# A change to a kernel

A Trainium2 kernel in raw Bass. Each change is traced through the code before it is run; then its result is given, and at the end why.

## The inputs

From the reference program:

~~~python
kernel_name = 'mk_vit_tower_postln_d1_tok_img768_r4_305197'
~~~

The reference program's inputs, by name, type and shape:

~~~text
x: float32 [32, 3, 96, 96]
L0_tok_W_proj: float32 [768, 192]
L0_tok_ln1_g: float32 [768]
L0_tok_ln1_b: float32 [768]
L0_tok_ln2_g: float32 [192]
L0_tok_ln2_b: float32 [192]
L0_attn_W_qkv: float32 [192, 576]
L0_attn_W_proj: float32 [192, 192]
L0_attn_b_proj: float32 [192]
L0_attn_temp: float32 [8, 1, 1]
L0_ffn_slot_params: float32 [192, 8, 4]
L0_ffn_scale: float32 []
L0_ffn_W_down: float32 [8, 192, 24]
L0_ffn_b_down: float32 [8, 24]
L0_ffn_W_up: float32 [8, 24, 192]
L0_ffn_b_up: float32 [8, 192]
~~~

## The kernel

This version passes the check below. Parts that the changes do not touch are left out, as marked.

~~~python
from contextlib import ExitStack
import numpy as np
import concourse.bass as bass
from concourse import mybir
F32 = mybir.dt.float32
ACT = mybir.ActivationFunctionType
ALU = mybir.AluOpType
AX = mybir.AxisListType
B, CH, IMG, PATCH = 32, 3, 96, 16
SIDE = IMG // PATCH
TOK = SIDE * SIDE
NTOK = B * TOK
D = 192
HEADS, DH = 8, D // 8
PD = CH * PATCH * PATCH
KC = PD // 128
GI = 3
NG = (B + GI - 1) // GI
F = D // 2
NE, NP = 8, 4
SL = NE * NP
HID = D // 8
HB = ((0, 4), (4, 8), (8, NG))
NEG = -1.0e30
EPS_TOK, EPS_LN, EPS_L2 = 1e-6, 1e-5, 1e-6
def images(g):
    return min(GI, B - g * GI)
def tokens(g):
    return images(g) * TOK
def build(nc, x, x_t, w_tok, ln1_g, ln1_b, ln2_g, ln2_b, g2col, b2col, w_qkv, w_proj, b_proj, temp, slots, scale,
          w_down, b_down, w_up, b_up, ident_h, imgsel_h, negmask_h, pads_h, out):
    ctx = ExitStack()
    with ctx:
        def sb(name, shape):
            return ctx.enter_context(nc.sbuf_tensor(name, shape, F32))
        def sem(name):
            return ctx.enter_context(nc.semaphore(name))
        ident = sb("ident", [128, 128])
        imgsel = sb("imgsel", [128, GI])
# ... lines 40 to 50 left out
        g2row = sb("g2row", [128, D])
# ... lines 52 to 60 left out
        spn = sb("spn", [F, 2, NP])
        spe = sb("spe", [F, 2, NP])
# ... lines 63 to 69 left out
        phalf = sb("phalf", [128, 8])
        NB = 4
# ... lines 72 to 76 left out
        y1 = sb("y1", [128, NB, D])
        xT = sb("xT", [128, KC * NTOK])
        st2 = sb("st2", [128, 2, 6])
# ... lines 80 to 103 stand in the diff
        yT = sb("yT", [F, NY, 2, GI, TOK])
        st3 = sb("st3", [128, 2, 6])
# ... lines 106 to 123 left out
        cT = sb("cT", [GI * SL, NG, GI * TOK])
        xt = sb("xt", [F, 2, B, NE, NP])
        hb = sb("hb", [128, 2, B, NE, NP])
        NQ = 3
        yt = sb("yt", [GI * SL, NQ, D])
        z2 = sb("z2", [128, NQ, D])
        st4 = sb("st4", [128, 2, 6])
        mv4 = sb("mv4", [128, NG, 2])
        var4 = sb("var4", [128, NG])
        rstd4 = sb("rstd4", [128, NG])
# ... lines 134 to 176 stand in the diff
        ln1_in = sem("ln1_in")
        wtok_in = sem("wtok_in")
# ... lines 179 to 182 left out
        attn_in = sem("attn_in")
        slots_in = sem("slots_in")
        experts_in = sem("experts_in")
        out_done = [sem(f"out_done{i}") for i in range(NQ)]
        cleared = sem("cleared")
        wqk_ready = sem("wqk_ready")
        wv_ready = sem("wv_ready")
        rowsum_ready = sem("rowsum_ready")
        sp_sq = sem("sp_sq")
        sp_sum = sem("sp_sum")
        sp_root = sem("sp_root")
# ... lines 194 to 196 left out
        sp_ready = sem("sp_ready")
# ... lines 198 to 207 left out
        y1_ready = sem("y1_ready")
# ... lines 209 to 214 left out
        htp_ready = sem("htp_ready")
        hT_ready = sem("hT_ready")
        rmul_ready = sem("rmul_ready")
# ... lines 218 to 220 left out
        qk_ready = sem("qk_ready")
        nrmp_ready = sem("nrmp_ready")
        nsq_ready = sem("nsq_ready")
# ... lines 224 to 235 stand in the diff
        yp_ready = sem("yp_ready")
        rden_ready = sem("rden_ready")
        y_ready = sem("y_ready")
        prp_ready = sem("prp_ready")
        z_ready = sem("z_ready")
# ... lines 241 to 248 left out
        xnT_ready = sem("xnT_ready")
        lgp_ready = sem("lgp_ready")
        lm_ready = sem("lm_ready")
# ... lines 252 to 255 left out
        eD_ready = sem("eD_ready")
        rD_ready = sem("rD_ready")
        eD_scaled = sem("eD_scaled")
        dcp_ready = sem("dcp_ready")
        dm_ready = sem("dm_ready")
        cT_ready = sem("cT_ready")
        xtlp_ready = sem("xtlp_ready")
        xt_ready = sem("xt_ready")
        hp_ready = sem("hp_ready")
        hb_ready = sem("hb_ready")
# ... lines 266 to 323 left out
        def _(pe):
            def offset():
                pe.wait_ge(ln1_in, 32)
                pe.wait_ge(wtok_in, 16)
                for kc in range(KC):
                    mm = pe.matmul(bwp(), b1[:, kc:kc + 1].broadcast_to([128, 128]), wt[:, kc, :],
                                   start=kc == 0, stop=kc == KC - 1)
                mm.then_inc(bwp_ready, 1)
            def column_means():
                pe.wait_ge(share_set, 1)
                for kc in range(KC):
                    pe.wait_ge(wg_ready, kc + 1)
                    mm = pe.matmul(csp(), share[:, :], wg[:, kc, :], start=kc == 0, stop=kc == KC - 1)
                mm.then_inc(csp_ready, 1)
            def token(g):
# ... lines 339 to 363 stand in the diff
                                   start=f == 0, stop=f == 1)
                mm.then_inc(qkp_ready, 1)
            def norms(g):
                pe.wait_ge(sq_ready, g + 1)
                if g >= 1:
                    pe.wait_ge(nsq_ready, g)
                for j in range(2):
                    for m in range(2):
                        mm = pe.matmul(nrmp(g)[:, 2 * j + m, :],
                                       sq[0:tokens(g), g % 2, j, 4 * m:4 * m + 4, :].rearrange("p h d -> p (h d)"),
                                       imgsel[0:tokens(g), 0:images(g)], start=True, stop=True)
                mm.then_inc(nrmp_ready, 1)
# ... lines 376 to 387 stand in the diff
                if g >= 1:
                    pe.wait_ge(v_ready, g)
                for m in range(2):
                    for f in range(2):
                        mm = pe.matmul(vp(g)[:, m, :], wv[:, f, 4 * m:4 * m + 4, :].rearrange("p h d -> p (h d)"),
                                       hT[:, f, t0:t0 + tokens(g)], start=f == 0, stop=f == 1)
                mm.then_inc(vp_ready, 1)
            def mix(g):
# ... lines 396 to 402 stand in the diff
                                       vT[:, m, g * GI + i, :], start=True, stop=True)
# ... lines 404 to 419 stand in the diff
                mm.then_inc(xntp_ready, 1)
# ... lines 421 to 427 stand in the diff
                                   start=f == 0, stop=f == 1)
# ... lines 429 to 451 stand in the diff
                mm.then_inc(xtlp_ready, 1)
            def hidden(b):
                i0, i1 = HB[b][0] * GI, min(B, HB[b][1] * GI)
                pe.wait_ge(xt_ready, HB[b][1])
                if b >= 2:
                    pe.wait_ge(hb_ready, b - 1)
                for n in range(NE):
                    j = n % 4
                    for f in range(2):
                        mm = pe.matmul(hp(b, i1 - i0)[32 * j:32 * j + HID, n // 4, :, :], wd[:, f, n, :],
                                       xt[:, f, i0:i1, n, :], start=f == 0, stop=f == 1,
                                       tile_position=(0, 32 * j))
                mm.then_inc(hp_ready, 1)
            def slot_out(g):
                i0, ni = g * GI, images(g)
                pe.wait_ge(hb_ready, 1 + sum(g >= e for _, e in HB[:-1]))
                if g >= 2:
                    pe.wait_ge(yt_ready, g - 1)
                for e in range(2):
                    mm = pe.matmul(ytp(g), hb[:, e, i0:i0 + ni, :, :].rearrange("p i n q -> p (i n q)"),
                                   wu[:, e, :], start=e == 0, stop=e == 1)
                mm.then_inc(ytp_ready, 1)
# ... lines 474 to 479 stand in the diff
                          start=True, stop=True).then_inc(yop_ready, 1)
# ... lines 481 to 487 stand in the diff
                if g >= 2:
                    turn_h(g - 2)
# ... lines 490 to 549 stand in the diff
                dve.wait_ge(ln1_in, 32)
                dve.wait_ge(wtok_in, 16)
                for kc in range(KC):
                    dve.tensor_scalar(wg[:, kc, :], wt[:, kc, :], g1[:, kc:kc + 1], None,
                                      ALU.mult).then_inc(wg_ready, 1)
# ... lines 555 to 571 left out
            def ln2_stats(g):
# ... lines 573 to 577 left out
                dve.scalar_tensor_tensor(y1[0:n, g % NB, :], tokp(g), rstd1[0:n, g:g + 1], bw[0:n, :],
                                         ALU.mult, ALU.add).then_inc(y1_ready, 1)
                dve.wait_ge(y1_ready, g + 1)
                if g >= 2:
                    dve.wait_ge(mv2_ready, g - 1)
                dve.bn_stats(st2[0:n, g % 2, :], y1[0:n, g % NB, :]).then_inc(st2_ready, 1)
                dve.wait_ge(st2_ready, g + 1)
                dve.bn_aggr(mv2[0:n, g, :], st2[0:n, g % 2, :]).then_inc(mv2_ready, 1)
# ... lines 586 to 595 stand in the diff
                for f in range(2):
                    dve.tensor_copy(wqk[:, f, :, :, :],
                                    wraw[:, f, :, :, 0:2].rearrange("p h d j -> p j h d")).then_inc(wqk_ready, 1)
                dve.wait_ge(cleared, 8)
                for f in range(2):
                    dve.tensor_copy(wv[:, f, :, 0:DH], wraw[:, f, :, :, 2]).then_inc(wv_ready, 1)
            def slot_weights():
                dve.wait_ge(slots_in, 32)
                dve.tensor_tensor(spsq[:, :, :, :], spraw[:, :, :, :], spraw[:, :, :, :],
                                  ALU.mult).then_inc(sp_sq, 1)
                dve.wait_ge(sp_sq, 1)
                dve.tensor_reduce(spn[:, :, :], spsq[:, :, :, :].rearrange("p f n q -> p f q n"),
                                  AX.X, ALU.add).then_inc(sp_sum, 1)
                dve.wait_ge(sp_root, 1)
                dve.tensor_scalar(spn[:, :, :], spe[:, :, :], EPS_L2, None, ALU.add).then_inc(sp_eps, 1)
                dve.wait_ge(sp_eps, 1)
                dve.reciprocal(spe[:, :, :], spn[:, :, :]).then_inc(sp_inv, 1)
                dve.wait_ge(sp_inv, 1)
                for f in range(2):
                    ins = dve.tensor_tensor(spsq[:, f, :, :], spraw[:, f, :, :],
                                            spe[:, f, :].unsqueeze(1).broadcast_to([F, NE, NP]), ALU.mult)
                ins.then_inc(sp_scaled, 1)
                dve.wait_ge(sp_scaled, 1)
                for i in range(GI):
                    ins = dve.tensor_scalar(sp3[:, :, i, :, :].rearrange("p f n q -> p f (n q)"),
                                            spsq[:, :, :, :].rearrange("p f n q -> p f (n q)"),
                                            scl[:, 0:1], None, ALU.mult)
                ins.then_inc(sp_ready, 1)
            def norm_sums(g):
# ... lines 625 to 670 stand in the diff
                if g >= NY:
                    dve.wait_ge(prp_ready, g - NY + 1)
                dve.reciprocal(rden[:, g % NY, :, 0:ni], yp(g)[:, :, 0:ni, TOK]).then_inc(rden_ready, 1)
                dve.wait_ge(rden_ready, g + 1)
                dve.tensor_tensor(yT[:, g % NY, :, 0:ni, :], yp(g)[:, :, 0:ni, 0:TOK],
                                  rden[:, g % NY, :, 0:ni].unsqueeze(3).broadcast_to([F, 2, ni, TOK]),
                                  ALU.mult).then_inc(y_ready, 1)
            def residual(g):
                n = tokens(g)
                dve.wait_ge(prp_ready, g + 1)
                dve.wait_ge(r_ready, g + 1)
                dve.tensor_tensor(z[0:n, g, :], prp(g), z[0:n, g, :], ALU.add).then_inc(z_ready, 1)
                dve.wait_ge(z_ready, g + 1)
                dve.bn_stats(st3[0:n, g % 2, :], z[0:n, g, :]).then_inc(st3_ready, 1)
                dve.wait_ge(st3_ready, g + 1)
                dve.bn_aggr(mv3[0:n, g, :], st3[0:n, g % 2, :]).then_inc(mv3_ready, 1)
# ... lines 687 to 708 left out
            def max_d(g):
                s = images(g) * SL
                dve.wait_ge(ltp_ready, g + 1)
                if g >= NX:
                    dve.wait_ge(eD_ready, g - NX + 1)
                dve.tensor_reduce(mD[0:s, g % NX:g % NX + 1], ltp(g), AX.X, ALU.max,
                                  negate=True).then_inc(mD_ready, 1)
            def scale_d(g):
                n, s = tokens(g), images(g) * SL
                dve.wait_ge(eD_ready, g + 1)
                dve.wait_ge(eC_ready, g + 1)
                dve.reciprocal(rC[0:n, g:g + 1], sC[0:n, g:g + 1])
                dve.reciprocal(rD[0:s, g:g + 1], sD[0:s, g:g + 1]).then_inc(rD_ready, 1)
                dve.wait_ge(rD_ready, g + 1)
                dve.tensor_scalar(eD[0:s, g % NX, 0:n], eD[0:s, g % NX, 0:n], rD[0:s, g:g + 1], None,
                                  ALU.mult).then_inc(eD_scaled, 1)
            def take_d(g):
                n, s = tokens(g), images(g) * SL
                dve.wait_ge(dcp_ready, g + 1)
# ... lines 728 to 739 stand in the diff
                if g >= NQ:
                    dve.wait_ge(yop_ready, g - NQ + 1)
                dve.tensor_tensor(yt[0:s, g % NQ, :], ytp(g), bu[0:s, :], ALU.add).then_inc(yt_ready, 1)
            def last_residual(g):
# ... lines 744 to 751 left out
            def last_norm(g):
                n = tokens(g)
                dve.wait_ge(rstd4_ready, g + 1)
                if g >= NQ:
                    dve.wait_ge(out_done[g % NQ], 16 * (g // NQ))
                dve.tensor_scalar(o4[0:n, g % NQ, :], z2[0:n, g % NQ, :], mv4[0:n, g, 0:1],
                                  rstd4[0:n, g:g + 1], ALU.subtract, ALU.mult).then_inc(o4_ready, 1)
            token_weights()
            x_stats(0)
            for s in range(NG + 1):
                if s + 1 < NG:
                    x_stats(s + 1)
                if s < NG:
# ... lines 765 to 805 stand in the diff
                t0 = g * GI * TOK
                act.wait_ge(htp_ready, g + 1)
                for f in range(2):
                    ins = act.activation(hT[:, f, t0:t0 + tokens(g)], htp(g)[:, f, :], ACT.Identity,
                                         bias=b2[:, f:f + 1], scale=g2[:, f:f + 1])
                ins.then_inc(hT_ready, 1)
            def take_qk(g):
                n, ni = tokens(g), images(g)
# ... lines 814 to 816 left out
                if g >= NK:
                    act.wait_ge(gramp_ready, g - NK + 1)
# ... lines 819 to 829 stand in the diff
                act.activation(vT[:, :, i0:i0 + ni, 0:TOK], vp(g).rearrange("p m (i n) -> p m i n", i=ni),
                               ACT.Copy).then_inc(v_ready, 1)
            def exp_e(g):
# ... lines 833 to 841 stand in the diff
                    act.wait_ge(lgp_ready, g - NX + 1)
                act.activation(xnT[:, g % NX, :, 0:tokens(g)], xntp(g), ACT.Copy).then_inc(xnT_ready, 1)
            def exp_c(g):
                n, s = tokens(g), images(g) * SL
                act.wait_ge(mC_ready, g + 1)
                if g >= NX:
                    act.wait_ge(dcp_ready, g - NX + 1)
                act.activation(eC[0:n, g % NX, 0:s], lm[0:n, g % NX, 0:s], ACT.Exp,
                               bias=mC[0:n, g % NX:g % NX + 1], accum_out=sC[0:n, g:g + 1]).then_inc(eC_ready, 1)
            def exp_d(g):
                n, s = tokens(g), images(g) * SL
# ... lines 853 to 858 stand in the diff
                for n in range(NE):
                    r = slice(32 * (n % 4), 32 * (n % 4) + HID)
                    ins = act.activation(hb[r, n // 4, i0:i1, n, :], hp(b, i1 - i0)[r, n // 4, :, :],
# ... lines 862 to 890 stand in the diff
            pool.memset(mhalf[:, :], -0.5).then_inc(cleared, 1)
            pool.memset(phalf[:, :], 0.5)
# ... lines 893 to 900 stand in the diff
            pool.memset(hb[:, :, :, :, :], 0.0).then_inc(cleared, 1)
            pool.wait_ge(cleared, 8)
# ... lines 903 to 910 left out
            def ln2_root(g):
                n = tokens(g)
                pool.wait_ge(mv2_ready, g + 1)
                pool.tensor_scalar(var2[0:n, g:g + 1], mv2[0:n, g, 1:2], EPS_TOK, None,
                                   ALU.add).then_inc(var2_ready, 1)
                pool.wait_ge(var2_ready, g + 1)
                pool.tensor_tensor(rstd2[0:n, g:g + 1], var2[0:n, g:g + 1], mhalf[0:n, 0:1],
                                   ALU.pow).then_inc(rstd2_ready, 1)
# ... lines 919 to 925 stand in the diff
                ni = images(g)
                pool.wait_ge(nsq_ready, g + 1)
                pool.tensor_tensor(rn[:, g, :, 0:ni], nsq[:, g, :, 0:ni],
                                   mhalf[:, :].rearrange("p (j i) -> p j i", j=4)[:, :, 0:ni],
                                   ALU.pow).then_inc(rn_ready, 1)
                pool.wait_ge(rn_ready, g + 1)
                pool.tensor_tensor(rqt[:, g, :, 0:ni], rn[:, g, 0:2, 0:ni],
                                   tempc[:, :].unsqueeze(2).broadcast_to([128, 2, ni]),
                                   ALU.mult).then_inc(rqt_ready, 1)
            def ln3_root(g):
# ... lines 936 to 944 left out
            def ln4_root(g):
# ... lines 946 to 950 left out
                pool.tensor_tensor(rstd4[0:n, g:g + 1], var4[0:n, g:g + 1], mhalf[0:n, 0:1],
                                   ALU.pow).then_inc(rstd4_ready, 1)
            ln1_root(0)
            for g in range(NG):
# ... lines 955 to 976 stand in the diff
    token = np.arange(128) // TOK
    imgsel = (token[:, None] == np.arange(GI)[None, :]).astype(np.float32)
    slot = np.arange(GI * SL) // SL
    negmask = np.where(token[:, None] == slot[None, :], 0.0, NEG).astype(np.float32)
    unused = (np.arange(128) % 32 >= DH).astype(np.float32)
    pads = np.stack([unused, unused * np.float32(NEG)], axis=1).astype(np.float32)
    return {"ident": np.eye(128, dtype=np.float32), "imgsel": imgsel, "negmask": negmask, "pads": pads}
# ... lines 984 to 1021 left out
~~~

## The check

Each version is built for the chip and then run in the instruction-level simulator with its race detector on. The run must end, and the outputs must be finite and agree with the reference within bounds. A version can fail by a data race, a semaphore race, a deadlock, NaN or inf, wrong values, a read of memory that it has not written, or a refusal by the build. The simulator fills memory that was never written with NaN and refuses most reads of bytes that still belong to an earlier tile. The race detector takes semaphore waits and drains, with what follows from them, as order. Queue order serves between TensorE's matmuls and transposes, except in the row-tile case below; on another engine it does not order a compute instruction's write after an earlier compute instruction's read, whatever the distance. It also counts as data races, when nothing orders them, two engines on one PSUM bank and 32-partition quadrant, reads included; two matmuls from different row tiles of one tiling mode into one bank and quadrant; and two Pool instructions in which different Q7 cores both read or both write the same 16 partitions, the cores being counted from each operand's start partition. A wait on an engine's compute instruction covers its earlier compute instructions. Most reads of SBUF or PSUM bytes last written under another tensor's name are refused, padding included.

## Change 1, to the kernel above

~~~diff
--- before.py
+++ after.py
@@ -80,24 +80,23 @@
         mv2 = sb("mv2", [128, NG, 2])
         var2 = sb("var2", [128, NG])
         rstd2 = sb("rstd2", [128, NG])
-        NN = 4
-        n2 = sb("n2", [128, NN, D])
         z = sb("z", [128, NG, D])
         hT = sb("hT", [F, 2, NTOK])
         NK = 3
-        kp = sb("kp", [128, NK, HEADS, 32])
-        qm = sb("qm", [128, NK, GI, D])
+        qp = sb("qp", [128, NK, HEADS, 32])
+        km = sb("km", [128, NK, GI, D])
         sq = sb("sq", [128, 2, 2, HEADS, 32])
         nsq = sb("nsq", [128, NG, 4, GI])
         rn = sb("rn", [128, NG, 4, GI])
         rqt = sb("rqt", [128, NG, 2, GI])
         NS = 4
-        e1 = sb("e1", [128, NS, 2, GI, 32])
-        e2 = sb("e2", [128, NS, 2, GI, 32])
+        rkb = sb("rkb", [128, 2, 2, GI, 32])
+        sc = sb("sc", [128, 2, 2, GI, DH])
+        e2 = sb("e2", [128, NS, 2, GI, DH])
         mx = sb("mx", [128, NS, 2, GI])
         pr = sb("pr", [128, NS, 2, GI, 32])
-        PTW = 3 * DH + 32
-        pt = sb("pt", [128, NS, 2 * GI, PTW])
+        pc = sb("pc", [128, 2, 2 * GI, 32])
+        pt = sb("pt", [128, NS, 2 * GI, F])
         vT = sb("vT", [128, 2, B, TOK + 1])
         NY = 3
         rden = sb("rden", [F, NY, 2, GI])
@@ -134,43 +133,43 @@
         o4 = sb("o4", [128, NQ, D])
         ps = ctx.enter_context(nc.psum_tensor("ps", [128, 8, 512], F32))
         def csp():
-            return ps[:, 4, 0:D]
+            return ps[:, 0, 0:D]
         def bwp():
-            return ps[:, 5, 0:D]
+            return ps[:, 1, 0:D]
         def tokp(g):
-            return ps[0:tokens(g), g % 4, 0:D]
+            return ps[0:tokens(g), 6 + g % 2, 0:D]
         def htp(g):
-            return ps[0:F, 6 + g % 2, 0:2 * GI * TOK].rearrange("p (f n) -> p f n", f=2)[:, :, 0:tokens(g)]
+            return ps[0:F, 5, 0:2 * GI * TOK].rearrange("p (f n) -> p f n", f=2)[:, :, 0:tokens(g)]
         def qkp(g):
-            return ps[0:tokens(g), g % 2, 0:2 * D]
+            return ps[0:tokens(g), 0, 0:2 * D]
+        def vp(g):
+            return ps[:, 1, 0:2 * GI * TOK].rearrange("p (m n) -> p m n", m=2)[:, :, 0:tokens(g)]
         def nrmp(g):
             return ps[:, 2, 0:4 * GI].rearrange("p (j i) -> p j i", j=4)[:, :, 0:images(g)]
         def gramp(g):
-            return ps[:, 3:5, 0:GI * F].rearrange("p b (i c) -> p b i c", i=GI)
-        def vp(g):
-            return ps[:, 5, 0:2 * GI * TOK].rearrange("p (m n) -> p m n", m=2)[:, :, 0:tokens(g)]
+            return ps[:, 3, 0:2 * GI * DH].rearrange("p (m i e) -> p m i e", m=2, i=GI)[:, :, 0:images(g), :]
         def yp(g):
-            return ps[0:F, 6, 0:2 * GI * (TOK + 1)].rearrange("p (m i n) -> p m i n", m=2, i=GI)
+            return ps[0:F, 4, 0:2 * GI * (TOK + 1)].rearrange("p (m i n) -> p m i n", m=2, i=GI)
         def prp(g):
-            return ps[0:tokens(g), 7, 0:D]
+            return ps[0:tokens(g), 4, 0:D]
         def xntp(g):
-            return ps[0:F, g % 2, 0:2 * GI * TOK].rearrange("p (f n) -> p f n", f=2)[:, :, 0:tokens(g)]
+            return ps[0:F, 5, 0:2 * GI * TOK].rearrange("p (f n) -> p f n", f=2)[:, :, 0:tokens(g)]
         def lgp(g):
-            return ps[0:tokens(g), 2, 0:images(g) * SL]
+            return ps[0:tokens(g), 6, 0:images(g) * SL]
         def ltp(g):
-            return ps[0:images(g) * SL, 3, 0:tokens(g)]
+            return ps[0:images(g) * SL, 6, 0:tokens(g)]
         def dp(g):
-            return ps[0:tokens(g), 4 + g % 2, 0:images(g) * SL]
+            return ps[0:tokens(g), 7, 0:images(g) * SL]
         def cp(g):
-            return ps[0:images(g) * SL, 4 + g % 2, 128:128 + tokens(g)]
+            return ps[0:images(g) * SL, 7, 128:128 + tokens(g)]
         def xtlp(g):
-            return ps[0:F, 6 + g % 2, 0:2 * GI * SL].rearrange("p (f s) -> p f s", f=2)[:, :, 0:images(g) * SL]
+            return ps[0:F, 7, 0:2 * GI * SL].rearrange("p (f s) -> p f s", f=2)[:, :, 0:images(g) * SL]
         def hp(b, ni):
             return ps[:, b % 2, 0:2 * ni * NP].rearrange("p (e i s) -> p e i s", e=2, i=ni)
         def ytp(g):
             return ps[0:images(g) * SL, 2 + g % 2, 0:D]
         def yop(g):
-            return ps[0:tokens(g), 4 + g % 2, 0:D]
+            return ps[0:tokens(g), (4, 1)[g % 2], 0:D]
         x_in = [sem(f"x_in{g}") for g in range(NG)]
         xT_in = [sem(f"xT_in{g}") for g in range(NG)]
         ident_in = sem("ident_in")
@@ -224,12 +223,13 @@
         rn_ready = sem("rn_ready")
         rqt_ready = sem("rqt_ready")
         gramp_ready = sem("gramp_ready")
-        e1_ready = sem("e1_ready")
-        e1_turned = sem("e1_turned")
+        rkb_ready = sem("rkb_ready")
+        sc_ready = sem("sc_ready")
         e2_scaled = sem("e2_scaled")
         mx_ready = sem("mx_ready")
         e2_ready = sem("e2_ready")
         pr_ready = sem("pr_ready")
+        pc_ready = sem("pc_ready")
         pt_ready = sem("pt_ready")
         vp_ready = sem("vp_ready")
         v_ready = sem("v_ready")
@@ -339,25 +339,25 @@
                 n = tokens(g)
                 o = g * GI * TOK * KC
                 pe.wait_ge(xT_in[g], 16)
-                if g >= 4:
-                    pe.wait_ge(y1_ready, g - 3)
+                if g >= 2:
+                    pe.wait_ge(y1_ready, g - 1)
                 for kc in range(KC):
                     mm = pe.matmul(tokp(g), xT[:, o + kc * n:o + (kc + 1) * n], wc[:, kc, :],
                                    start=kc == 0, stop=kc == KC - 1)
                 mm.then_inc(tokp_ready, 1)
             def turn_h(g):
                 pe.wait_ge(n_ready, g + 1)
-                if g >= 2:
-                    pe.wait_ge(hT_ready, g - 1)
+                if g >= 1:
+                    pe.wait_ge(hT_ready, g)
                 for f in range(2):
-                    mm = pe.transpose(htp(g)[:, f, :], n2[0:tokens(g), g % NN, f * F:(f + 1) * F],
+                    mm = pe.transpose(htp(g)[:, f, :], z[0:tokens(g), g, f * F:(f + 1) * F],
                                       ident[0:tokens(g), 0:tokens(g)])
                 mm.then_inc(htp_ready, 1)
             def qk(g):
                 t0 = g * GI * TOK
                 pe.wait_ge(hT_ready, g + 1)
-                if g >= 2:
-                    pe.wait_ge(qk_ready, g - 1)
+                if g >= 1:
+                    pe.wait_ge(qk_ready, g)
                 for f in range(2):
                     mm = pe.matmul(qkp(g), hT[:, f, t0:t0 + tokens(g)],
                                    wqk[:, f, :, :, :].rearrange("p j h d -> p (j h d)"),
@@ -376,12 +376,13 @@
             def gram(g):
                 pe.wait_ge(qk_ready, g + 1)
                 if g >= 1:
-                    pe.wait_ge(e1_ready, g)
+                    pe.wait_ge(e2_scaled, g)
                 for m in range(2):
-                    mm = pe.matmul(gramp(g)[:, m, 0:images(g), :],
-                                   kp[0:tokens(g), g % NK, 4 * m:4 * m + 4, :].rearrange("p h d -> p (h d)"),
-                                   qm[0:tokens(g), g % NK, 0:images(g), m * F:(m + 1) * F],
-                                   start=True, stop=True)
+                    for j in range(4):
+                        h = 4 * m + j
+                        mm = pe.matmul(gramp(g)[32 * j:32 * j + 32, m, :, :], qp[0:tokens(g), g % NK, h, :],
+                                       km[0:tokens(g), g % NK, 0:images(g), DH * h:DH * h + DH],
+                                       start=True, stop=True, tile_position=(0, 32 * j))
                 mm.then_inc(gramp_ready, 1)
             def values(g):
                 t0 = g * GI * TOK
@@ -396,7 +397,7 @@
                 pe.wait_ge(pt_ready, g + 1)
                 pe.wait_ge(v_ready, g + 1)
                 if g >= 1:
-                    pe.wait_ge(y_ready, g)
+                    pe.wait_ge(z_ready, g)
                 for m in range(2):
                     for i in range(images(g)):
                         mm = pe.matmul(yp(g)[:, m, i, :], pt[:, g % NS, GI * m + i, 0:F],
@@ -404,16 +405,14 @@
                 mm.then_inc(yp_ready, 1)
             def project(g):
                 pe.wait_ge(y_ready, g + 1)
-                if g >= 1:
-                    pe.wait_ge(z_ready, g)
                 for m in range(2):
                     mm = pe.matmul(prp(g), yT[:, g % NY, m, 0:images(g), :].rearrange("p i n -> p (i n)"),
                                    wp[:, m, :], start=m == 0, stop=m == 1)
                 mm.then_inc(prp_ready, 1)
             def turn_xn(g):
                 pe.wait_ge(xn_ready, g + 1)
-                if g >= 2:
-                    pe.wait_ge(xnT_ready, g - 1)
+                if g >= 1:
+                    pe.wait_ge(xnT_ready, g)
                 for f in range(2):
                     mm = pe.transpose(xntp(g)[:, f, :], xn[0:tokens(g), g, f * F:(f + 1) * F],
                                       ident[0:tokens(g), 0:tokens(g)])
@@ -421,7 +420,7 @@
             def logits(g):
                 pe.wait_ge(xnT_ready, g + 1)
                 if g >= 1:
-                    pe.wait_ge(lm_ready, g)
+                    pe.wait_ge(eD_ready, g)
                 for f in range(2):
                     mm = pe.matmul(lgp(g), xnT[:, g % NX, f, 0:tokens(g)],
                                    sp3[:, f, 0:images(g), :, :].rearrange("p i n q -> p (i n q)"),
@@ -429,23 +428,19 @@
                 mm.then_inc(lgp_ready, 1)
             def turn_l(g):
                 pe.wait_ge(lm_ready, g + 1)
-                if g >= 1:
-                    pe.wait_ge(eD_ready, g)
                 pe.transpose(ltp(g), lm[0:tokens(g), g % NX, 0:images(g) * SL],
                              ident[0:tokens(g), 0:tokens(g)]).then_inc(ltp_ready, 1)
             def turn_dc(g):
                 n, s = tokens(g), images(g) * SL
                 pe.wait_ge(eD_scaled, g + 1)
                 pe.wait_ge(eC_ready, g + 1)
-                if g >= 2:
-                    pe.wait_ge(dm_ready, g - 1)
-                    pe.wait_ge(cT_ready, g - 1)
+                if g >= 1:
+                    pe.wait_ge(xt_ready, g)
                 pe.transpose(dp(g), eD[0:s, g % NX, 0:n], ident[0:s, 0:s])
                 pe.transpose(cp(g), eC[0:n, g % NX, 0:s], ident[0:n, 0:n]).then_inc(dcp_ready, 1)
             def slot_in(g):
                 pe.wait_ge(dm_ready, g + 1)
-                if g >= 2:
-                    pe.wait_ge(xt_ready, g - 1)
+                pe.wait_ge(cT_ready, g + 1)
                 for f in range(2):
                     mm = pe.matmul(xtlp(g)[:, f, :], xn[0:tokens(g), g, f * F:(f + 1) * F],
                                    dm[0:tokens(g), g % NX, 0:images(g) * SL], start=True, stop=True)
@@ -474,6 +469,10 @@
             def combine(g):
                 pe.wait_ge(yt_ready, g + 1)
                 pe.wait_ge(cT_ready, g + 1)
+                if g == 0:
+                    pe.wait_ge(z_ready, NG)
+                if g == 1:
+                    pe.wait_ge(hb_ready, 2)
                 if g >= 2:
                     pe.wait_ge(z2_ready, g - 1)
                 pe.matmul(yop(g), cT[0:images(g) * SL, g, 0:tokens(g)], yt[0:images(g) * SL, g % NQ, :],
@@ -481,7 +480,7 @@
             offset()
             column_means()
             pe.wait_ge(wc_ready, 1)
-            for g in range(NG):
+            for g in range(NG - 2):
                 token(g)
                 if g == 2:
                     pe.wait_ge(ident_in, 16)
@@ -490,60 +489,76 @@
             pe.wait_ge(wqk_ready, 2)
             pe.wait_ge(wv_ready, 2)
             pe.wait_ge(masks_in, 48)
-            pe.wait_ge(y1_ready, NG)
             pe.wait_ge(bw_ready, 1)
-            for s in range(NG + 5):
+            for s in range(NG + 3):
                 if s < NG:
                     qk(s)
-                if s < 2:
-                    turn_h(NG - 2 + s)
+                if s == 0:
+                    token(NG - 2)
+                    turn_h(NG - 4)
+                if s == 3:
+                    pe.wait_ge(sp_ready, 1)
+                    pe.wait_ge(y1_ready, NG)
+                if s >= 3:
+                    logits(s - 3)
+                if s < NG:
+                    norms(s)
+                if s == NG:
+                    pe.wait_ge(experts_in, 16 * (3 + 4))
+                    pe.wait_ge(qk_ready, NG)
+                    hidden(0)
+                if s > NG:
+                    slot_out(4 * (s - NG - 1))
+                    slot_out(4 * (s - NG - 1) + 1)
+                if s >= 3:
+                    turn_l(s - 3)
+                if s < NG:
+                    values(s)
+                if s == NG:
+                    pe.wait_ge(v_ready, NG)
+                    hidden(1)
+                if s == 0:
+                    token(NG - 1)
+                    turn_h(NG - 3)
+                if s == 1:
+                    turn_h(NG - 2)
+                    turn_h(NG - 1)
+                    pe.wait_ge(attn_in, 32)
+                if s > NG:
+                    combine(4 * (s - NG - 1))
+                    slot_out(4 * (s - NG - 1) + 2)
                 if 1 <= s <= NG:
-                    norms(s - 1)
+                    mix(s - 1)
+                if s >= 3:
+                    turn_dc(s - 3)
+                if s > NG:
+                    combine(4 * (s - NG - 1) + 1)
+                    slot_out(4 * (s - NG - 1) + 3)
+                if s < NG:
+                    gram(s)
+                if s >= 3:
+                    slot_in(s - 3)
+                if s > NG:
+                    combine(4 * (s - NG - 1) + 2)
+                if 1 <= s <= NG:
+                    project(s - 1)
                 if s == 2:
                     pe.wait_ge(hT_ready, NG)
                 if 2 <= s < NG + 2:
-                    values(s - 2)
-                    gram(s - 2)
-                if 4 <= s < NG + 4:
-                    mix(s - 4)
-                if s == 5:
-                    pe.wait_ge(attn_in, 32)
-                if s >= 5:
-                    project(s - 5)
-            pe.wait_ge(sp_ready, 1)
-            pe.wait_ge(qk_ready, NG)
-            pe.wait_ge(nsq_ready, NG)
-            pe.wait_ge(e1_ready, NG)
-            pe.wait_ge(v_ready, NG)
-            pe.wait_ge(y_ready, NG)
-            for s in range(NG + 4):
-                if s < NG:
-                    turn_xn(s)
-                if 1 <= s <= NG:
-                    logits(s - 1)
-                if 2 <= s <= NG + 1:
-                    turn_l(s - 2)
-                if 3 <= s <= NG + 2:
-                    turn_dc(s - 3)
-                if s == 4:
-                    pe.wait_ge(z_ready, NG)
-                if s >= 4:
-                    slot_in(s - 4)
-            pe.wait_ge(experts_in, 16 * (3 + 4))
-            pe.wait_ge(xnT_ready, NG)
-            hidden(0)
-            hidden(1)
-            pe.wait_ge(lm_ready, NG)
-            pe.wait_ge(eD_ready, NG)
-            pe.wait_ge(dm_ready, NG)
-            pe.wait_ge(cT_ready, NG)
-            for s in range(NG + 1):
-                if s == 1:
-                    hidden(2)
-                if s < NG:
-                    slot_out(s)
-                if s >= 1:
-                    combine(s - 1)
+                    turn_xn(s - 2)
+                if s == NG:
+                    pe.wait_ge(nsq_ready, NG)
+                    pe.wait_ge(e2_scaled, NG)
+                if s == NG + 1:
+                    combine(3)
+            hidden(2)
+            slot_out(8)
+            combine(7)
+            slot_out(9)
+            combine(8)
+            slot_out(10)
+            combine(9)
+            combine(10)
         @block.vector
         def _(dve):
             def token_weights():
@@ -586,10 +601,7 @@
             def ln2_norm(g):
                 n = tokens(g)
                 dve.wait_ge(rstd2_ready, g + 1)
-                if g >= NN:
-                    dve.wait_ge(htp_ready, g - NN + 1)
-                    dve.wait_ge(rmul_ready, g - NN + 1)
-                dve.tensor_scalar(n2[0:n, g % NN, :], y1[0:n, g % NB, :], mv2[0:n, g, 0:1],
+                dve.tensor_scalar(z[0:n, g, :], y1[0:n, g % NB, :], mv2[0:n, g, 0:1],
                                   rstd2[0:n, g:g + 1], ALU.subtract, ALU.mult).then_inc(n_ready, 1)
             def weights():
                 dve.wait_ge(wqkv_in, 16)
@@ -625,46 +637,38 @@
                 dve.wait_ge(nrmp_ready, g + 1)
                 dve.tensor_scalar(nsq[:, g, :, 0:images(g)], nrmp(g), pads[:, 0:1], None,
                                   ALU.add).then_inc(nsq_ready, 1)
-            def heads(g):
+            def scales(g):
                 ni = images(g)
-                dve.wait_ge(gramp_ready, g + 1)
                 dve.wait_ge(rn_ready, g + 1)
-                if g >= NS:
-                    dve.wait_ge(e1_turned, g - NS + 1)
-                for j in range(4):
-                    r = slice(32 * j, 32 * j + 32)
-                    ins = dve.tensor_tensor(
-                        e1[r, g % NS, :, 0:ni, 0:DH], gramp(g)[r, :, 0:ni, DH * j:DH * j + DH],
-                        rn[r, g, 2:4, 0:ni].unsqueeze(3).broadcast_to([32, 2, ni, DH]), ALU.mult)
-                ins.then_inc(e1_ready, 1)
-            def rows_e(g):
+                if g >= 2:
+                    dve.wait_ge(e2_scaled, g - 1)
+                dve.transpose(rkb[:, g % 2, :, 0:ni, :],
+                              rn[:, g, 2:4, 0:ni].unsqueeze(3).broadcast_to([128, 2, ni, 32])).then_inc(rkb_ready, 1)
+                dve.wait_ge(rkb_ready, g + 1)
+                dve.wait_ge(rqt_ready, g + 1)
+                dve.tensor_tensor(sc[:, g % 2, :, 0:ni, :], rkb[:, g % 2, :, 0:ni, 0:DH],
+                                  rqt[:, g, :, 0:ni].unsqueeze(3).broadcast_to([128, 2, ni, DH]),
+                                  ALU.mult).then_inc(sc_ready, 1)
+            def scores(g):
                 ni = images(g)
                 s = g % NS
-                v = e2[:, s, :, 0:ni, 0:DH]
-                dve.wait_ge(e1_ready, g + 1)
+                v = e2[:, s, :, 0:ni, :]
+                dve.wait_ge(gramp_ready, g + 1)
+                dve.wait_ge(sc_ready, g + 1)
                 if g >= NS:
                     dve.wait_ge(pr_ready, g - NS + 1)
-                dve.transpose(e2[:, s, :, :, :].rearrange("p m i e -> p (m i e)"),
-                              e1[:, s, :, :, :].rearrange("p m i e -> p (m i e)")).then_inc(e1_turned, 1)
-                dve.wait_ge(e1_turned, g + 1)
-                dve.wait_ge(rqt_ready, g + 1)
-                dve.tensor_tensor(v, v, rqt[:, g, :, 0:ni].unsqueeze(3).broadcast_to([128, 2, ni, DH]),
-                                  ALU.mult).then_inc(e2_scaled, 1)
+                dve.tensor_tensor(v, gramp(g), sc[:, g % 2, :, 0:ni, :], ALU.mult).then_inc(e2_scaled, 1)
                 dve.wait_ge(e2_scaled, g + 1)
                 dve.tensor_reduce(mx[:, s, :, 0:ni], v, AX.X, ALU.max).then_inc(mx_ready, 1)
                 dve.wait_ge(mx_ready, g + 1)
                 dve.tensor_tensor(v, v, mx[:, s, :, 0:ni].unsqueeze(3).broadcast_to([128, 2, ni, DH]),
                                   ALU.subtract).then_inc(e2_ready, 1)
-            def blocks(g):
-                s = g % NS
+            def turn_p(g):
                 dve.wait_ge(pr_ready, g + 1)
-                if g >= NS:
-                    dve.wait_ge(yp_ready, g - NS + 1)
-                for j in range(4):
-                    r = slice(32 * j, 32 * j + 32)
-                    ins = dve.transpose(pt[r, s, :, DH * j:DH * j + 32],
-                                        pr[r, s, :, :, :].rearrange("p m i e -> p (m i) e"))
-                ins.then_inc(pt_ready, 1)
+                if g >= 2:
+                    dve.wait_ge(pt_ready, g - 1)
+                dve.transpose(pc[:, g % 2, :, :].rearrange("p b d -> p (b d)"),
+                              pr[:, g % NS, :, :, :].rearrange("p m i e -> p (m i e)")).then_inc(pc_ready, 1)
             def y_norm(g):
                 ni = images(g)
                 dve.wait_ge(yp_ready, g + 1)
@@ -728,12 +732,6 @@
                 if g >= NX:
                     dve.wait_ge(xtlp_ready, g - NX + 1)
                 dve.tensor_copy(dm[0:n, g % NX, 0:s], dp(g)).then_inc(dm_ready, 1)
-                dve.tensor_copy(cT[0:s, g, 0:n], cp(g)).then_inc(cT_ready, 1)
-            def take_slots(g):
-                i0, ni = g * GI, images(g)
-                dve.wait_ge(xtlp_ready, g + 1)
-                dve.tensor_copy(xt[:, :, i0:i0 + ni, :, :].rearrange("p f i n q -> p f (i n q)"),
-                                xtlp(g)).then_inc(xt_ready, 1)
             def slot_bias(g):
                 s = images(g) * SL
                 dve.wait_ge(ytp_ready, g + 1)
@@ -765,41 +763,66 @@
                     ln2_stats(s)
                 if s == 2:
                     weights()
-                if s >= 1:
+                if 1 <= s < NG - 1:
                     ln2_norm(s - 1)
-            slot_weights()
-            for s in range(1, NG + 7):
+                if s == NG - 2:
+                    slot_weights()
+                if s == NG - 1:
+                    ln2_norm(NG - 3)
+                    norm_sums(0)
+                if s >= NG - 1:
+                    ln2_norm(s - 1)
+            scales(0)
+            for s in range(1, NG + 3):
                 if s <= NG:
-                    norm_sums(s - 1)
+                    scores(s - 1)
+                if s >= 3:
+                    mask_logits(s - 3)
+                if s <= NG:
+                    turn_p(s - 1)
+                if s < NG:
+                    norm_sums(s)
+                if s >= 3:
+                    max_d(s - 3)
                 if 2 <= s < NG + 2:
-                    heads(s - 2)
-                    rows_e(s - 2)
-                if 3 <= s < NG + 3:
-                    blocks(s - 3)
-                if 4 <= s < NG + 4:
-                    y_norm(s - 4)
-                if 5 <= s < NG + 5:
-                    residual(s - 5)
-                if s >= 6 and s - 6 < NG:
-                    h1(s - 6)
-            for s in range(NG + 5):
+                    h1(s - 2)
+                if s >= 3:
+                    scale_d(s - 3)
+                if s > NG:
+                    slot_bias(4 * (s - NG - 1))
+                    slot_bias(4 * (s - NG - 1) + 1)
+                if s <= NG:
+                    y_norm(s - 1)
+                if s > NG:
+                    last_residual(4 * (s - NG - 1))
+                    slot_bias(4 * (s - NG - 1) + 2)
+                if s >= 3:
+                    take_d(s - 3)
                 if s < NG:
-                    mask_logits(s)
-                if 1 <= s <= NG:
-                    max_d(s - 1)
-                if 2 <= s <= NG + 1:
-                    scale_d(s - 2)
-                if 3 <= s <= NG + 2:
-                    take_d(s - 3)
-                if 4 <= s <= NG + 3:
-                    take_slots(s - 4)
-            for s in range(NG + 2):
-                if s < NG:
-                    slot_bias(s)
-                if 1 <= s <= NG:
-                    last_residual(s - 1)
-                if s >= 2:
-                    last_norm(s - 2)
+                    scales(s)
+                if s > NG:
+                    last_norm(4 * (s - NG - 1))
+                    last_residual(4 * (s - NG - 1) + 1)
+                    slot_bias(4 * (s - NG - 1) + 3)
+                    last_norm(4 * (s - NG - 1) + 1)
+                    last_residual(4 * (s - NG - 1) + 2)
+                    last_norm(4 * (s - NG - 1) + 2)
+                if s <= NG:
+                    residual(s - 1)
+                if s == NG + 1:
+                    last_residual(3)
+                    last_norm(3)
+            slot_bias(8)
+            last_residual(7)
+            slot_bias(9)
+            last_norm(7)
+            last_residual(8)
+            slot_bias(10)
+            last_norm(8)
+            last_residual(9)
+            last_norm(9)
+            last_residual(10)
+            last_norm(10)
         @block.scalar
         def _(act):
             def take_h(g):
@@ -819,11 +842,10 @@
                 p = qkp(g).rearrange("p (j h d) -> p (j h) d", j=2, h=HEADS)
                 act.activation(sq[0:n, g % 2, :, :, 0:DH].rearrange("p j h d -> p (j h) d"), p,
                                ACT.Square).then_inc(sq_ready, 1)
-                act.activation(kp[0:n, g % NK, :, 0:DH], p[:, HEADS:2 * HEADS, :], ACT.Copy)
                 for i in range(ni):
-                    ins = act.activation(qm[0:n, g % NK, i, :], qkp(g)[:, 0:D], ACT.Copy,
-                                         scale=imgsel[0:n, i:i + 1])
-                ins.then_inc(qk_ready, 1)
+                    act.activation(km[0:n, g % NK, i, :], qkp(g)[:, D:2 * D], ACT.Copy,
+                                   scale=imgsel[0:n, i:i + 1])
+                act.activation(qp[0:n, g % NK, :, 0:DH], p[:, 0:HEADS, :], ACT.Copy).then_inc(qk_ready, 1)
             def take_v(g):
                 i0, ni = g * GI, images(g)
                 act.wait_ge(vp_ready, g + 1)
@@ -833,9 +855,17 @@
                 ni = images(g)
                 act.wait_ge(e2_ready, g + 1)
                 if g >= NS:
-                    act.wait_ge(pt_ready, g - NS + 1)
-                act.activation(pr[:, g % NS, :, 0:ni, 0:DH], e2[:, g % NS, :, 0:ni, 0:DH], ACT.Exp,
+                    act.wait_ge(pc_ready, g - NS + 1)
+                act.activation(pr[:, g % NS, :, 0:ni, 0:DH], e2[:, g % NS, :, 0:ni, :], ACT.Exp,
                                bias=pads[:, 1:2]).then_inc(pr_ready, 1)
+            def place_p(g):
+                act.wait_ge(pc_ready, g + 1)
+                if g >= NS:
+                    act.wait_ge(yp_ready, g - NS + 1)
+                for j in range(4):
+                    r = slice(32 * j, 32 * j + 32)
+                    ins = act.activation(pt[r, g % NS, :, DH * j:DH * j + DH], pc[r, g % 2, :, 0:DH], ACT.Copy)
+                ins.then_inc(pt_ready, 1)
             def take_xn(g):
                 act.wait_ge(xntp_ready, g + 1)
                 if g >= NX:
@@ -853,6 +883,16 @@
                 act.wait_ge(mD_ready, g + 1)
                 act.activation(eD[0:s, g % NX, 0:n], ltp(g), ACT.Exp,
                                bias=mD[0:s, g % NX:g % NX + 1], accum_out=sD[0:s, g:g + 1]).then_inc(eD_ready, 1)
+            def take_c(g):
+                n, s = tokens(g), images(g) * SL
+                act.wait_ge(dcp_ready, g + 1)
+                act.wait_ge(dm_ready, g + 1)
+                act.activation(cT[0:s, g, 0:n], cp(g), ACT.Copy).then_inc(cT_ready, 1)
+            def take_slots(g):
+                i0, ni = g * GI, images(g)
+                act.wait_ge(xtlp_ready, g + 1)
+                act.activation(xt[:, :, i0:i0 + ni, :, :].rearrange("p f i n q -> p f (i n q)"),
+                               xtlp(g), ACT.Copy).then_inc(xt_ready, 1)
             def gelu(b):
                 i0, i1 = HB[b][0] * GI, min(B, HB[b][1] * GI)
                 act.wait_ge(hp_ready, b + 1)
@@ -862,29 +902,40 @@
                                          ACT.Gelu, bias=bd[r, n // 4:n // 4 + 1])
                 ins.then_inc(hb_ready, 1)
             act.wait_ge(ln2_in, 32)
-            for g in range(NG - 2):
+            for g in range(NG - 4):
                 take_h(g)
             act.wait_ge(masks_in, 48)
             act.wait_ge(cleared, 8)
             for s in range(NG + 3):
-                if s < 2:
-                    take_h(NG - 2 + s)
+                if 1 <= s <= NG:
+                    exp_e(s - 1)
+                if s >= 3:
+                    exp_c(s - 3)
+                if 1 <= s <= NG:
+                    place_p(s - 1)
                 if s < NG:
                     take_qk(s)
+                if s == 0:
+                    take_h(NG - 4)
+                if s < NG:
+                    take_v(s)
+                if s == 0:
+                    take_h(NG - 3)
+                if s == 1:
+                    take_h(NG - 2)
+                    take_h(NG - 1)
+                if s >= 3:
+                    exp_d(s - 3)
+                    take_c(s - 3)
+                    take_slots(s - 3)
+                if s == NG:
+                    act.wait_ge(experts_in, 16 * (3 + 4))
+                    gelu(0)
                 if 2 <= s < NG + 2:
-                    take_v(s - 2)
-                if s >= 3:
-                    exp_e(s - 3)
-            for s in range(NG + 2):
-                if s < NG:
-                    take_xn(s)
-                if 1 <= s <= NG:
-                    exp_c(s - 1)
-                if s >= 2:
-                    exp_d(s - 2)
-            act.wait_ge(experts_in, 16 * (3 + 4))
-            for b in range(len(HB)):
-                gelu(b)
+                    take_xn(s - 2)
+                if s == NG:
+                    gelu(1)
+            gelu(2)
         @block.gpsimd
         def _(pool):
             pool.memset(share[:, :], 1.0 / PD).then_inc(share_set, 1)
@@ -893,8 +944,7 @@
             pool.memset(wv[:, :, :, :], 0.0).then_inc(cleared, 1)
             pool.memset(wu[:, :, :], 0.0).then_inc(cleared, 1)
             pool.memset(sq[:, :, :, :, :], 0.0)
-            pool.memset(kp[:, :, :, :], 0.0).then_inc(cleared, 1)
-            pool.memset(e1[:, :, :, :, :], 0.0)
+            pool.memset(qp[:, :, :, :], 0.0).then_inc(cleared, 1)
             pool.memset(pr[:, :, :, :, :], 0.0).then_inc(cleared, 1)
             pool.memset(pt[:, :, :, :], 0.0).then_inc(cleared, 1)
             pool.memset(vT[:, :, :, TOK:TOK + 1], 1.0).then_inc(cleared, 1)
@@ -919,7 +969,8 @@
             def keep_h(g):
                 n = tokens(g)
                 pool.wait_ge(n_ready, g + 1)
-                pool.tensor_tensor(z[0:n, g, :], n2[0:n, g % NN, :], g2row[0:n, :], ALU.mult).then_inc(rmul_ready, 1)
+                pool.wait_ge(htp_ready, g + 1)
+                pool.tensor_tensor(z[0:n, g, :], z[0:n, g, :], g2row[0:n, :], ALU.mult).then_inc(rmul_ready, 1)
                 pool.wait_ge(rmul_ready, g + 1)
                 pool.tensor_tensor(z[0:n, g, :], z[0:n, g, :], b2row[0:n, :], ALU.add).then_inc(r_ready, 1)
             def qk_root(g):
@@ -955,22 +1006,20 @@
                 if g + 1 < NG:
                     ln1_root(g + 1)
                 ln2_root(g)
-                if g == 1:
+                if g == NG - 2:
                     pool.wait_ge(rows_in, 48)
                     pool.tensor_tensor(b2row[:, :], b2row[:, :], bprow[:, :], ALU.add).then_inc(rowsum_ready, 1)
-                    pool.wait_ge(rowsum_ready, 1)
-                if g >= 1:
-                    keep_h(g - 1)
-            keep_h(NG - 1)
             pool.wait_ge(attn_in, 32)
             pool.wait_ge(sp_sum, 1)
             pool.tensor_tensor(spe[:, :, :], spn[:, :, :],
                                phalf[0:F, :].rearrange("p (f q) -> p f q", f=2), ALU.pow).then_inc(sp_root, 1)
-            for s in range(NG + 4):
+            pool.wait_ge(rowsum_ready, 1)
+            for s in range(NG + 1):
                 if s < NG:
                     qk_root(s)
-                if s >= 4:
-                    ln3_root(s - 4)
+                    keep_h(s)
+                if s >= 1:
+                    ln3_root(s - 1)
             for g in range(NG):
                 ln4_root(g)
 def constants():
~~~

### Trace

**Step 1. The diff, in order.**
- Buffers: `n2` goes and `z` takes its place. `kp`/`qm` become `qp`/`km`. `e1` goes. `rkb`, `sc` and `pc` are new. `pt` narrows to F columns.
- PSUM: csp/qkp in bank 0, bwp/vp in 1, nrmp in 2, gramp in 3, yp/prp in 4, htp/xntp in 5, lgp/ltp in 6, dp/cp/xtlp in 7, tokp in 6 + g % 2, yop in 4 or 1.
- Semaphores: `rkb_ready`, `sc_ready` and `pc_ready` are added. `e1_ready` and `e1_turned` go.
- PE: the reuse waits of token, turn_h, qk, gram, mix, project, turn_xn, logits, turn_l, turn_dc, slot_in and combine change, and the phases merge into one schedule.
- DVE: `ln2_norm` writes `z`. `scales`, `scores` and `turn_p` replace `heads`, `rows_e` and `blocks`. The loops are merged, and `slot_weights` moves inside the first loop.
- ACT: `place_p`, `take_c` and `take_slots` are added, and the order is new.
- Pool: memsets are trimmed, `keep_h` works in place on `z`, and it moves into the `qk_root` loop. The `rowsum` add moves to g == NG - 2.

**Step 2. Constants.** B = 32 and GI = 3, so NG = 34 // 3 = 11. The last group has 2 images, 72 tokens; the others have 108. NG - 1 = 10, NG - 2 = 9, NG - 3 = 8.

**Step 3. Clears.** Does `cleared` still reach 8? The increments are mhalf 1, wv 2, wu 3, qp 4, pr 5, pt 6, vT 7 and hb 8. The `sq` memset precedes the `qp` memset on the same engine and is covered by its increment. The count is 8, as `pool.wait_ge(cleared, 8)` needs.

**Step 4. Attention algebra.** `gramp[32j+d, m, i, e]` comes from `qp` (stationary, 32 columns) and the masked `km` (moving). Partitions are q's d and the free axis is k's e. The k norm is therefore needed along the free axis. `rkb` transposes 32x32 blocks of `rn[:, g, 2:4]` broadcast 32 wide, which gives rkb[32j+d, .., e] = rn[32j+e, ..]. That is the right factor. Rows d >= 24 have zero `qp` columns, `pads[:, 0:1]` keeps their norms finite, and the bias `pads[:, 1:2]` makes their exp 0. `pt` rows e >= 24 come from `pr` columns 24..31, cleared to 0. The values agree with the former form.

**Step 5. Column tiles of gram.** Four outputs start at partitions 32j with `tile_position=(0, 32 * j)`. The Trainium skill's page on TensorE says the output's start partition is the column tile, which holds here. All are in bank 3 but in different quadrants, and each matmul is complete on its own.

**Step 6. Early PE loop.** `for g in range(NG - 2)` runs token(0..8) with turn_h(0..6). token(2) waits `y1_ready` 1 and token(8) waits 7, against two banks, 6 and 7, so each bank has been read. turn_h(6) waits `hT_ready` 6, and ACT runs take_h(0..6) first. Then come qk(0), token(9) with `y1_ready` 8, turn_h(7) with `n_ready` 8, norms(0), values(0), and token(10) with `y1_ready` 9. Each of these needs only DVE trips up to s = 8.

**Step 7. The first DVE loop by hand.** Each trip s runs x_stats(s+1), ln2_stats(s), then the norms.
- s = 0: ln2_stats(0), no norm.
- s = 1: ln2_stats(1), ln2_norm(0).
- s = 5: ln2_stats(5), ln2_norm(4).
- s = 9: ln2_stats(9), ln2_norm(8) because 9 < NG - 1, then `slot_weights()`.
- s = 10: ln2_stats(10), `ln2_norm(NG - 3)` = ln2_norm(8) a second time, norm_sums(0), ln2_norm(9).
- s = 11: ln2_norm(10).

Two questions arise: what does `slot_weights` wait for at s = 9, and what does the repeated ln2_norm(8) do?

**Step 8. slot_weights at s = 9.** It increments `sp_sum` and then stands at `dve.wait_ge(sp_root, 1)`. The only increment of `sp_root` is on Pool, `phalf... ALU.pow).then_inc(sp_root, 1)`. Where is that in Pool's queue? It stands at the indentation of `for g in range(NG):`, after the loop whose body calls `ln2_root(g)`. Pool must therefore first finish ln2_root(10).

ln2_root(10) begins with `pool.wait_ge(mv2_ready, g + 1)`, that is 11. `mv2_ready` is incremented once in each ln2_stats. When DVE stands in slot_weights, ln2_stats(0..9) have run and the value is 10. The eleventh comes from ln2_stats(10), at s = 10, behind slot_weights on the same DVE queue. The skill's PSUM page calls the VectorE and GpSimdE queues strict FIFO, so neither can pass the blocked wait.

The cycle is: DVE waits `sp_root`, Pool waits `mv2_ready` 11, and ln2_stats(10) sits behind the DVE wait. Could Pool reach the pow earlier? The g == NG - 2 branch holds only the `rows_in` wait and the `rowsum_ready` add, so it cannot. Before the change, slot_weights followed the whole loop, when `mv2_ready` was already 11. The move made the cycle.

**Step 9. What the others do meanwhile.** PE can issue token(10) and turn_h(8), whose `n_ready` 9 is met. It stops by turn_h(9) at s = 1, which wants `n_ready` 10 while the value is 9. Nothing on PE or ACT increments `sp_root` or `mv2_ready`.

**Step 10. The repeated ln2_norm(8).** If it were reached, it would rewrite `z[8]` with no wait on turn_h(8), which reads `z[8]` after `n_ready` 9. It would also raise `n_ready` to 10 before z[9] exists, so turn_h(9) could read too early. That is a data race of its own, but it lies at s = 10, behind the blocked wait.

**Step 11. Races before the hang.** csp and bwp in banks 0 and 1 are followed by qk(0) only after `wc_ready` and `bw_ready`. htp in bank 5 is guarded by `hT_ready` g. Pool's `keep_h` waits both `n_ready` and `htp_ready`, and it comes after the blocked point. `ln2_stats`' reuse wait on y1 is in left-out lines. No printed access before the stop is left unordered.

**Step 12. Weighing.** The cycle in step 8 holds on every schedule and is met before the duplicate norm can execute. The forecast is a deadlock with DVE in slot_weights and Pool in ln2_root(10). The race in step 10 ranks second, since its instruction is never reached.

Verdict before the run: it deadlocks (chance of passing: 2 in 100).

### Result

The version deadlocked.

~~~text
DeadlockException: Deadlock detected!
simulate(): machine quiescent with 26 timeline(s) still parked — deadlock:
  core 0 I-107: parked on SemWait { wait: SyncWait { sync_type: semaphore, id: 223, ant_name: Some("o4_ready"), wait_mode: sem_ge_imm, wait_value: Some(1), wait_reg: None }, receive_overhead_ns: 0 }
  core 0 I-1235: parked on SemWait { wait: SyncWait { sync_type: semaphore, id: 141, ant_name: Some("sp_root"), wait_mode: sem_ge_imm, wait_value: Some(1), wait_reg: None }, receive_overhead_ns: 7 }
  core 0 I-2020: parked on SemWait { wait: SyncWait { sync_type: semaphore, id: 179, ant_name: Some("e2_ready"), wait_mode: sem_ge_imm, wait_value: Some(1), wait_reg: None }, receive_overhead_ns: 8 }
[cut]
~~~

## Trying a fix

Step 8 found this fault: I-1235 parked on `sp_root` at 1 is DVE in `slot_weights`, ahead of `ln2_stats(10)`. The other printed parks follow downstream; the list is cut. The repair also removes step 10's repeated `ln2_norm(NG - 3)`, the neighbouring slip in that loop.

~~~diff
--- before.py
+++ after.py
@@ -766,8 +766,6 @@
                 if 1 <= s < NG - 1:
                     ln2_norm(s - 1)
-                if s == NG - 2:
+                if s == NG - 1:
                     slot_weights()
-                if s == NG - 1:
-                    ln2_norm(NG - 3)
                     norm_sums(0)
                 if s >= NG - 1:
~~~

At s = NG - 1, `ln2_stats(10)` precedes `slot_weights`, so `mv2_ready` reaches 11 and Pool can reach the `sp_root` increment. With the duplicate gone, `n_ready` rises once per group to 11, and `z[8]` is written once. The new risk is the merged schedule. Its printed waits were followed to `combine(10)` without a cycle, but the waits of `mask_logits`, `h1` and `last_residual` are left out. A pass is likely. Chance of passing: 79 in 100.

The patched version passed the check.

The run confirms the cure in the simulator: `ln2_stats(10)` now precedes the `sp_root` wait. The patched version was not run on a chip, and neither half was tested alone. The forecast's "`z[8]` is written once" holds for `ln2_norm` only, because `keep_h(8)` writes it twice more, `residual(8)` once and `h1(8)` once. The patch gives up calling `slot_weights` a trip earlier. The call must still precede `scales(0)`. That waits for `rn_ready`, whose Pool instruction in `qk_root(0)` stands behind `pool.wait_ge(sp_sum, 1)`, and `slot_weights` is what raises `sp_sum`.

## Why change 1 failed

A wait may move forward only if the increment it needs depends on nothing still behind it. The order comes from the program order of the DVE and Pool blocks and from the Trainium skill's PSUM page, by which both queues are strict FIFO. The earlier kernel called `slot_weights()` after the whole DVE loop, which protected it. By these queues a chip would hang too, though no chip run shows it.

The trace in hindsight. Step 8 decided it, and its cause is the real one.

Step 9's bound, "It stops by turn_h(9)", holds. Within it, PE stops earlier in trip s = 1, at `norms(1)`. Its first wait is `sq_ready` at 2, whose producer `take_qk(1)` stands behind `exp_e(0)`, the ACT wait on `e2_ready`. Its next wait, `nsq_ready` at 1, could not be met either, since `norm_sums(0)` is behind the blocked DVE wait. The outcome is unchanged.

The result settles that DVE stands at `sp_root`. The second fault, the repeated `ln2_norm(8)` of step 10, was never reached in a run; the patched version drops `ln2_norm(NG - 3)`. Step 11's ordering of csp and bwp rests partly on left-out lines for `wc_ready` and `bw_ready`.

To carry over. When a block with a cross-engine wait moves into an earlier loop, find the increments it needs and list every wait ahead of them on their queues. Check that none needs, directly or through another queue, an instruction still behind the moved block.
